# A change to a kernel

A Trainium2 kernel in raw Bass. Each change is traced through the code before it is run; then its result is given, and at the end why.

## The inputs

From the reference program:

~~~python
kernel_name = 'mk_gnn_preln_d1_gnn_r8_954763'
_drawn_inputs = setup_inputs
def setup_inputs(seed: int=0):
    np.random.seed(seed)
    _w = jnp.asarray
    def _rec_inputs():
        import jax
        import jax.numpy as jnp
        _gk = jax.random.key(seed)
        x = -0.000202 + 1 * jax.random.normal(jax.random.fold_in(_gk, 1), (12500, 128), jnp.float32)
        src = jax.random.randint(jax.random.fold_in(_gk, 2), (400000,), 0, 12500, jnp.int32)
        dst = jax.random.randint(jax.random.fold_in(_gk, 3), (400000,), 0, 12500, jnp.int32)
        _o = jnp.argsort(dst, stable=True)
        src = src[_o]
        dst = dst[_o]
        return (x, src, dst)
    x, src, dst = _rec_inputs()
    def _L0_gnn_setup():
        import jax, jax.numpy as jnp
        import numpy as np
        N_NODES = 6250
        N_EDGES = 100000
        DIM = 128
        BN_EPS = 1e-05
        key = jax.random.key(seed)
        ks = jax.random.split(key, 12)
        d = DIM
        s = 1.0 / np.sqrt(d)
        x = jax.random.normal(ks[0], (N_NODES, d), dtype=jnp.float32)
        edge_index = jax.random.randint(ks[1], (2, N_EDGES), 0, N_NODES, dtype=jnp.int64)
        W_msg = jax.random.uniform(ks[2], (d, d), jnp.float32, -s, s)
        b_msg = jax.random.uniform(ks[3], (d,), jnp.float32, -s, s)
        sa = 1.0 / np.sqrt(2 * d)
        W_att = jax.random.uniform(ks[4], (2 * d, 1), jnp.float32, -sa, sa)
        b_att = jax.random.uniform(ks[5], (1,), jnp.float32, -sa, sa)
        W_ih = jax.random.uniform(ks[6], (3 * d, d), jnp.float32, -s, s)
        b_ih = jax.random.uniform(ks[7], (3 * d,), jnp.float32, -s, s)
        W_hh = jax.random.uniform(ks[8], (3 * d, d), jnp.float32, -s, s)
        b_hh = jax.random.uniform(ks[9], (3 * d,), jnp.float32, -s, s)
        gamma = jnp.ones((d,), jnp.float32)
        beta = jnp.zeros((d,), jnp.float32)
        return {'x': x, 'edge_index': edge_index, 'W_msg': W_msg, 'b_msg': b_msg, 'W_att': W_att, 'b_att': b_att, 'W_ih': W_ih, 'b_ih': b_ih, 'W_hh': W_hh, 'b_hh': b_hh, 'gamma': gamma, 'beta': beta}
    _L0_gnn_all = _L0_gnn_setup()
    _L0_gnn_in = {k: v for k, v in _L0_gnn_all.items() if k in ('W_msg', 'b_msg', 'W_att', 'b_att', 'W_ih', 'b_ih', 'W_hh', 'b_hh', 'gamma', 'beta')}
    del _L0_gnn_all
    return {'x': x, 'src': src, 'dst': dst, 'L0_gnn_W_msg': _L0_gnn_in['W_msg'], 'L0_gnn_b_msg': _L0_gnn_in['b_msg'], 'L0_gnn_W_att': _L0_gnn_in['W_att'], 'L0_gnn_b_att': _L0_gnn_in['b_att'], 'L0_gnn_W_ih': _L0_gnn_in['W_ih'], 'L0_gnn_b_ih': _L0_gnn_in['b_ih'], 'L0_gnn_W_hh': _L0_gnn_in['W_hh'], 'L0_gnn_b_hh': _L0_gnn_in['b_hh'], 'L0_gnn_gamma': _L0_gnn_in['gamma'], 'L0_gnn_beta': _L0_gnn_in['beta']}
def setup_inputs(seed=0):
    import zlib
    import numpy as np
    out = dict(_drawn_inputs(seed))
    spreads = {'L0_gnn_gamma': (1.0, 0.2), 'L0_gnn_beta': (0.0, 0.1)}
    factors = {'L0_gnn_b_ih': 4.688, 'L0_gnn_b_hh': 4.889}
    for name, (base, spread) in spreads.items():
        noise = np.random.default_rng([zlib.crc32(name.encode()), seed]).standard_normal(out[name].shape)
        drawn = base * np.exp(spread * noise) if base else spread * noise
        out[name] = jnp.asarray(drawn.astype(out[name].dtype))
    for name, factor in factors.items():
        out[name] = (out[name] * factor).astype(out[name].dtype)
    return out
~~~

## The kernel

This version passes the check below. Parts that the changes do not touch are left out, as marked.

~~~python
from contextlib import ExitStack
import concourse.bass as bass
from concourse import mybir
F32 = mybir.dt.float32
I32 = mybir.dt.int32
U32 = mybir.dt.uint32
ALU = mybir.AluOpType
ACT = mybir.ActivationFunctionType
# ... lines 9 to 15 stand in the diff
EPS = 1e-5
BOUNDED = "node ids and counts of blocks: 0 to the number of nodes by their definition"
def up(n, m):
# ... lines 19 to 24 stand in the diff
    return (turn, b - k) if b >= k else (turn - 1, b - k + PER_TURN)
def wait_reuse(engine, semaphore, times):
    if not (isinstance(times, int) and times == 0):
        engine.wait_ge(semaphore, times)
def gnn_program(nc, x, src, dst, W_msg, b_msg, W_att, b_att, W_ih, b_ih, W_hh, b_hh, gamma, beta, out):
    NODES, D = x.shape
    EDGES = src.shape[0]
    assert D == P and EDGES % P == 0
    TILES = EDGES // P
    ROWS = next(r for r in range(P, 0, -1) if TILES % r == 0)
    COLS = TILES // ROWS
    STEPS = up(TILES, SLOTS)
    TURNS = STEPS // SLOTS
    EXTRA = up((NODES - 1) // P, SLOTS)
# ... lines 39 to 45 stand in the diff
    LAST = NODES - (CHUNKS - 1) * CHUNK
    FULL_TURNS = (CHUNKS - 1) // PER_TURN
# ... lines 48 to 53 stand in the diff
    ex_starts_dram = nc.dram_tensor("extra_starts", (EXTRA, 1), I32, kind="Internal").ap()
    def width_of(c):
        return LAST if isinstance(c, int) and c == CHUNKS - 1 else CHUNK
    with ExitStack() as ctx:
        def sb(name, shape, dt=F32):
            return ctx.enter_context(nc.sbuf_tensor(name, shape, dt))
        def sem(name):
            return ctx.enter_context(nc.semaphore(name))
        def sems(name, n):
            return [sem(f"{name}{i}") for i in range(n)]
        ident = sb("ident", [P, P])
        ones = sb("ones", [P, P])
        before = sb("before", [P, P])
        lane = sb("lane", [P, P])
        lane_p = sb("lane_p", [P, 1])
        eps = sb("eps", [P, 1])
        w_table = sb("w_table", [P, ROW])
        w_att_dst = sb("w_att_dst", [P, 1])
        w_att_dst_wide = sb("w_att_dst_wide", [P, P])
# ... lines 73 to 80 left out
        src_cols = sb("src_cols", [P, STEPS + EXTRA + SLOTS])
        dst_cols = sb("dst_cols", [P, STEPS + EXTRA])
        records = sb("records", [1, TURNS + EXTRA_TURNS, REC], I32)
        agg = sb("agg", [P, PAD])
        region = sb("region", [P, max(PAD, CHUNKS * CHUNK)])
        dst_score = region[:, 0:PAD]
# ... lines 87 to 103 left out
        xbuf = sb("xbuf", [P, 4, TPC, P])
        zbuf = sb("zbuf", [P, 2, TPC, P])
        hbuf = sb("hbuf", [P, 2, CHUNK])
        rows_out = sb("rows_out", [P, 2, TPC, ROW])
        stats = sb("stats", [P, 2, TPC, 6])
        mv = sb("mv", [P, 2, TPC, 2])
        std = sb("std", [P, 2, TPC])
        rstd = sb("rstd", [P, 2, TPC])
        edge_int = sb("edge_int", [ROWS, 4, 2, P], I32)
# ... lines 113 to 120 stand in the diff
        t_blk = sb("t_blk", [P, P])
        n_blk = sb("n_blk", [P, P])
        bn_all = sb("bn_all", [P, BLOCKS, 6])
        bn_mv = sb("bn_mv", [P, 2])
        bn = sb("bn", [P, 4])
# ... lines 126 to 134 stand in the diff
        firsts_loaded = sem("firsts_loaded")
        records_loaded = sem("records_loaded")
        consts_made = sem("consts_made")
        waits_passed = sem("waits_passed")
        wide_made = sem("wide_made")
# ... lines 140 to 145 left out
        agg_zeroed = sem("agg_zeroed")
        x_loaded = sems("x_loaded", 4)
        edges_loaded = sems("edges_loaded", 4)
        stats_done = sems("stats_done", 2)
# ... lines 150 to 156 stand in the diff
        score_summed = sem("score_summed")
        rows_done = sems("rows_done", 2)
        score_done = sem("score_done")
        table_stored = sems("table_stored", 2)
        h_stored = sems("h_stored", 2)
# ... lines 162 to 174 stand in the diff
        ex_counts_summed = sem("ex_counts_summed")
# ... lines 176 to 182 left out
        ex_idx_first = sem("ex_idx_first")
# ... lines 184 to 191 left out
        d_done = sem("d_done")
# ... lines 193 to 199 stand in the diff
        y_turned = sems("y_turned", 2)
        o_done = sems("o_done", 4)
        o_stored = sems("o_stored", 4)
        def record(turn, engine):
            _, values = nc.values_load_multi_w_load_instructions(
                records[0:1, bass.ds(turn, 1), 0:SLOTS + 1].rearrange("o t r -> o (t r)"), engines=[engine],
                min_val=0, max_val=NODES, skip_runtime_bounds_check_because=BOUNDED)
            return values
# ... lines 208 to 215 left out
        @block.sync
# ... lines 217 to 223 stand in the diff
                else:
                    for j, n in tiles_of(LAST):
                        sp.dma_start(xbuf[0:n, b, j, :], x[c * CHUNK + j * P:c * CHUNK + j * P + n, :]
                                     ).then_inc(x_loaded[b], 16)
# ... lines 228 to 234 left out
            def store_h(turn, b):
                c = PER_TURN * turn + b
                sp.wait_ge(h_done[b % 2], uses(turn, b, 2) + 1)
                sp.dma_start(hT_dram[:, bass.ds(c * CHUNK, width_of(c))], hbuf[:, b % 2, 0:width_of(c)]
                             ).then_inc(h_stored[b % 2], 16)
            def store_rows(turn, b):
                c = PER_TURN * turn + b
                sp.wait_ge(rows_done[b % 2], uses(turn, b, 2) + 1)
                if width_of(c) == CHUNK:
                    sp.dma_start(table[bass.ds(c * CHUNK, CHUNK), :].rearrange("(t p) d -> p t d", p=P),
                                 rows_out[:, b % 2, :, :]).then_inc(table_stored[b % 2], 16)
                else:
                    for j, n in tiles_of(LAST):
                        sp.dma_start(table[c * CHUNK + j * P:c * CHUNK + j * P + n, :],
                                     rows_out[0:n, b % 2, j, :]).then_inc(table_stored[b % 2], 16)
# ... lines 250 to 264 stand in the diff
                    load_edges(0, b)
            sp.dma_start(w_table[:, 0:D], W_msg).then_inc(table_consts, 16)
            sp.dma_start(w_table[:, D:ROW], W_att[0:D, :]).then_inc(table_consts, 16)
            sp.dma_start(w_att_dst[:, :], W_att[D:2 * D, :]).then_inc(table_consts, 16)
# ... lines 269 to 275 left out
            whole = TILES // SLOTS
# ... lines 277 to 290 left out
            for g in range(3):
                sp.dma_start(b_gates[:, g:g + 1], b_ih[g * P:(g + 1) * P].rearrange("(d o) -> d o", o=1)
                             ).then_inc(gru_consts, 16)
                sp.dma_start(b_gates[:, 3 + g:4 + g], b_hh[g * P:(g + 1) * P].rearrange("(d o) -> d o", o=1)
# ... lines 295 to 301 stand in the diff
                sp.wait_ge(ex_made, 1)
# ... lines 303 to 306 left out
            sp.wait_ge(h_stored[0], 16 * (CHUNKS // 2 + 1))
            sp.wait_ge(h_stored[1], 16 * (CHUNKS // 2))
# ... lines 309 to 331 left out
        def _(pool):
# ... lines 333 to 337 left out
            nc.gpsimd.iota(lane_p[:, :], [[0, 1]], base=0, channel_multiplier=1,
                           allow_small_or_imprecise_dtypes=True).then_inc(consts_made, 1)
            pool.wait_ge(consts_made, 5)
            nc.gpsimd.affine_select(out=ident[:, :], in_=ones[:, :], compare_op=ALU.is_equal, fill=0.0, base=0,
                                    pattern=[[1, P]], channel_multiplier=-1).then_inc(consts_made, 1)
            nc.gpsimd.affine_select(out=before[:, :], in_=ones[:, :], compare_op=ALU.is_gt, fill=0.0, base=0,
                                    pattern=[[1, P]], channel_multiplier=-1).then_inc(consts_made, 1)
# ... lines 345 to 365 stand in the diff
                    row_ring[:, j, :], None, table,
                    bass.IndirectOffsetOnAxis(ap=idx_ring[:, j:j + 1], axis=0)).then_inc(gathered[j], 16)
# ... lines 368 to 380 stand in the diff
            pool.wait_ge(more_totalled, 2)
            with any_extra(pool, ENGINE.Pool):
                pool.wait_ge(ex_idx_made, 1)
                for i, edges in enumerate((src, dst)):
                    nc.gpsimd.indirect_dma_start(
                        ex_int[0:EXTRA, i, :], None, edges.rearrange("(t e) -> t e", e=P),
                        bass.IndirectOffsetOnAxis(ap=ex_idx[0:EXTRA, :], axis=0)).then_inc(ex_gathered, 16)
                pool.wait_ge(ex_idx_first, SLOTS)
                with pool.Fori(TURNS, TURNS + EXTRA_TURNS) as turn:
                    steps(turn)
        @block.scalar
        def _(act):
            def iteration(turn, b):
# ... lines 394 to 429 stand in the diff
                iteration(0, b)
# ... lines 431 to 451 stand in the diff
                                     ).then_inc(r_done, 1)
                nc.scalar.activation(z_blk[:, 0:w], ps[:, 7, Z_SUM][:, 0:w], ACT.Sigmoid, bias=b_rz[:, 1:2]
                                     ).then_inc(z_gate_done, 1)
            def gru_n(c, w):
                act.wait_ge(u_done, c + 1)
                nc.scalar.activation(n_blk[:, 0:w], t_blk[:, 0:w], ACT.Tanh, bias=b_gates[:, 2:3]).then_inc(n_done, 1)
# ... lines 458 to 474 stand in the diff
            with any_extra(act, ENGINE.Activation):
                act.wait_ge(ex_kept, 1)
                for j in range(SLOTS):
                    nc.scalar.copy(idx_ring[:, j:j + 1], src_cols[:, STEPS + j:STEPS + j + 1]).then_inc(ex_idx_first, 1)
                act.wait_ge(ex_records, 16)
                with act.Fori(TURNS, TURNS + EXTRA_TURNS) as turn:
                    starts = record(turn, ENGINE.Activation)
# ... lines 482 to 498 stand in the diff
            gru_rz(BLOCKS - 1, LAST_BLOCK)
            gru_n(BLOCKS - 1, LAST_BLOCK)
            act.wait_ge(bn_line, 1)
            nc.scalar.activation(bn[:, 0:1], bn_mv[:, 1:2], ACT.Sqrt, bias=eps[:, 0:1]).then_inc(bn_std, 1)
            act.wait_ge(bn_line, 5)
            def scale_step(turn, b):
# ... lines 505 to 507 left out
                nc.scalar.activation(hbuf[:, r, 0:w], agg[:, bass.ds(c * CHUNK, w)], ACT.Identity,
                                     bias=bn[:, 3:4], scale=bn[:, 2:3]).then_inc(y_done[r], 1)
# ... lines 510 to 516 left out
        def _(dve):
# ... lines 518 to 521 left out
                dve.wait_ge(dve_line, line[0])
# ... lines 523 to 538 stand in the diff
                        last = nc.vector.bn_aggr(mv[0:n, r, j, :], stats[0:n, r, j, :])
# ... lines 540 to 556 stand in the diff
                                rows_out[:, r, 2 * half:2 * half + 2, :],
                                ps[:, 2 + 2 * r + half, :].rearrange("p (t d) -> p t d", t=2)[:, :, 0:ROW],
                                b_table[:, :].unsqueeze(1).broadcast_to((P, 2, ROW)), ALU.add)
                    else:
                        for j, n in tiles_of(LAST):
# ... lines 562 to 571 stand in the diff
                                    ).then_inc(wide_made, 1)
            for b in range(1, PER_TURN):
                iteration(0, b)
# ... lines 575 to 581 stand in the diff
            link(nc.vector.tensor_scalar(more_i[:, :], more_i[:, :], P.bit_length() - 1, None, ALU.arith_shift_right))
            link(nc.vector.tensor_copy(more_f[:, :], more_i[:, :]))
            nc.vector.tensor_reduce(more_row[:, :], more_f[:, :], AX_X, ALU.add).then_inc(more_counted, 1)
# ... lines 585 to 595 left out
            nc.vector.tensor_tensor(b_rz[:, :], b_gates[:, 0:2], b_gates[:, 3:5], ALU.add).then_inc(gates_kept, 1)
            for g in range(2):
                dve.wait_ge(gates_turned, g + 1)
                nc.vector.tensor_copy(gates[:, 3 * g:3 * g + 3, :],
# ... lines 600 to 618 stand in the diff
                nc.vector.scalar_tensor_tensor(out=t_blk[:, 0:w], in0=ps[:, 7, H_N][:, 0:w], scalar=b_gates[:, 5:6],
                                               in1=r_blk[:, 0:w], op0=ALU.add, op1=ALU.mult).then_inc(t_done, 1)
# ... lines 621 to 623 left out
            def gru_new(c, w):
                dve.wait_ge(n_done, c + 1)
                dve.wait_ge(h_loaded, 16 * (c + 1))
                new = agg[:, bass.ds(c * P, w)]
                nc.vector.tensor_tensor(t_blk[:, 0:w], h_blk[:, 0:w], n_blk[:, 0:w], ALU.subtract).then_inc(d_done, 1)
                dve.wait_ge(d_done, c + 1)
                nc.vector.tensor_tensor(t_blk[:, 0:w], z_blk[:, 0:w], t_blk[:, 0:w], ALU.mult).then_inc(e_done, 1)
                dve.wait_ge(e_done, c + 1)
                nc.vector.tensor_tensor(new, n_blk[:, 0:w], t_blk[:, 0:w], ALU.add).then_inc(new_done, 1)
                dve.wait_ge(new_done, c + 1)
                nc.vector.bn_stats(bn_all[:, bass.ds(c, 1), :].rearrange("p o s -> p (o s)"), new
                                   ).then_inc(block_free, 1)
            blocks_through = dve.alloc_register("dve_blocks_through")
            dve.reg_mov(blocks_through, 0)
# ... lines 638 to 662 stand in the diff
                dve.wait_ge(prefix_summed, 1)
                link(nc.vector.tensor_copy(row_before[:, :], ps[0:ROWS, 7, 0:1]))
                link(nc.vector.tensor_scalar(more_sum[:, :], more_sum[:, :], row_before[:, 0:1], None, ALU.add))
# ... lines 666 to 717 left out
            def out_step(turn, b):
# ... lines 719 to 721 left out
                if width_of(c) == CHUNK:
                    last = nc.vector.tensor_tensor(xbuf[:, b, :, :], ps[:, r, :].rearrange("p (t d) -> p t d", d=D),
                                                   x_again[:, bass.ds(c * TPC, TPC), :], ALU.add)
                else:
                    for j, n in tiles_of(LAST):
# ... lines 727 to 734 stand in the diff
                for b in range(PER_TURN):
# ... lines 736 to 738 left out
        def _(pe):
# ... lines 740 to 770 stand in the diff
            for b in range(1, PER_TURN):
                iteration(0, b)
# ... lines 773 to 779 stand in the diff
            pe.wait_ge(rows_done[0], CHUNKS // 2 + 1)
            pe.wait_ge(rows_done[1], CHUNKS // 2)
# ... lines 782 to 785 left out
            for g in range(2):
                for i in range(3):
                    last = nc.tensor.transpose(ps[:, 5 + g, i * P:(i + 1) * P], gates_nat[:, 3 * g + i, :], ident[:, :])
                last.then_inc(gates_turned, 1)
            pe.wait_ge(gates_kept, 3)
            pe.wait_ge(more_totalled, 2)
# ... lines 792 to 802 stand in the diff
                pe.wait_ge(block_free, c + 1)
                a, h = agg[:, bass.ds(c * P, w)], h_blk[:, 0:w]
# ... lines 805 to 807 left out
                nc.tensor.matmul(ps[:, 7, H_N][:, 0:w], gates[:, 5, :], h, start=True, stop=True)
                nc.tensor.matmul(ps[:, 7, I_N][:, 0:w], gates[:, 2, :], a, start=True, stop=True
# ... lines 810 to 818 stand in the diff
                for j in range(SLOTS):
# ... lines 820 to 826 stand in the diff
                pe.wait_ge(prefix_made, 1)
                nc.tensor.matmul(ps[0:ROWS, 7, 0:1], before[0:ROWS, 0:ROWS], more_sum[:, COLS - 1:COLS],
# ... lines 829 to 834 left out
                for i in range(2):
                    last = nc.tensor.transpose(ps[:, 6, i * P:i * P + EXTRA], ex_f[0:EXTRA, i, :],
# ... lines 837 to 878 left out
~~~

## The check

Each version is built for the chip and then run in the instruction-level simulator with its race detector on. The run must end, and the outputs must be finite and agree with the reference within bounds. A version can fail by a data race, a semaphore race, a deadlock, NaN or inf, wrong values, a read of memory that it has not written, or a refusal by the build. The simulator fills memory that was never written with NaN and refuses most reads of bytes that still belong to an earlier tile.

## Change 1, to the kernel above

~~~diff
--- before.py
+++ after.py
@@ -9,7 +9,9 @@
 AX_X = mybir.AxisListType.X
 ENGINE = mybir.EngineType
 P = 128
-SLOTS = 8
+SLOTS = 16
+RING = 4
+LAG = 2
 CHUNK = 512
 TPC = CHUNK // P
 PER_TURN = 4
@@ -19,6 +21,8 @@
     return -(-n // m) * m
 def tiles_of(width):
     return [(j, min(P, width - j * P)) for j in range(-(-width // P))]
+def earlier(turn, j, k):
+    return (j - k, turn + 1) if j >= k else (j - k + SLOTS, turn)
 def uses(turn, b, ring):
     return turn * (PER_TURN // ring) + b // ring
 def back(turn, b, k):
@@ -39,7 +43,7 @@
     EXTRA_TURNS = EXTRA // SLOTS
     assert EXTRA <= P and 0 < TILES % SLOTS
     ROW = D + 1
-    REC = 12
+    REC = SLOTS + 4
     READY = SLOTS
     PAD = NODES + P
     CHUNKS = -(-NODES // CHUNK)
@@ -48,6 +52,7 @@
     assert (CHUNKS - 1) % PER_TURN == 0 and FULL_TURNS > 1
     assert COLS == CHUNKS
     BLOCKS = -(-NODES // P)
+    X_PARTS = CHUNKS // 5
     LAST_BLOCK = NODES - (BLOCKS - 1) * P
     table = nc.dram_tensor("node_table", (NODES, ROW), F32, kind="Internal").ap()
     hT_dram = nc.dram_tensor("hT_spill", (P, NODES), F32, kind="Internal").ap()
@@ -113,8 +118,8 @@
         edge_f = sb("edge_f", [ROWS, 2, 2, P])
         idx_ring = sb("idx_ring", [P, SLOTS], U32)
         row_ring = sb("row_ring", [P, SLOTS, ROW])
-        gate_ring = sb("gate_ring", [P, SLOTS, P])
-        mask_ring = sb("mask_ring", [P, SLOTS, P])
+        gate_ring = sb("gate_ring", [P, RING, P])
+        mask_ring = sb("mask_ring", [P, RING, P])
         h_blk = sb("h_blk", [P, P])
         r_blk = sb("r_blk", [P, P])
         z_blk = sb("z_blk", [P, P])
@@ -126,9 +131,8 @@
         ps = ctx.enter_context(nc.psum_tensor("ps", [P, 8, 512], F32))
         def ps_rows(b, j):
             return ps[:, 2 + 2 * b + j // 2, (j % 2) * 256:(j % 2) * 256 + ROW]
-        BANKS = 4
         def ps_slot(j):
-            return ps[:, j % BANKS, 0:P]
+            return ps[:, j % RING, 0:P]
         R_SUM, Z_SUM, I_N, H_N = (slice(g * P, (g + 1) * P) for g in range(4))
         table_consts = sem("table_consts")
         gru_consts = sem("gru_consts")
@@ -150,7 +154,8 @@
         mv_done = sems("mv_done", 2)
         std_done = sems("std_done", 2)
         rstd_done = sems("rstd_done", 2)
-        z_done = sems("z_done", 4)
+        z_first_done = sems("z_first_done", 4)
+        z_rest_done = sems("z_rest_done", 4)
         z_turned = sems("z_turned", 2)
         h_done = sems("h_done", 2)
         rows_summed = sems("rows_summed", 2)
@@ -162,13 +167,12 @@
         edges_made = sems("edges_made", 2)
         edges_turned = sem("edges_turned")
         edges_kept = sem("edges_kept")
-        idx_first = sem("idx_first")
-        idx_ready = sems("idx_ready", SLOTS)
+        idx_ready = sems("idx_ready", SLOTS // RING)
         gathered = sems("gathered", SLOTS)
-        gate_ready = sems("gate_ready", SLOTS)
         mask_ready = sems("mask_ready", SLOTS)
         summed = sems("summed", SLOTS)
-        added = sems("added", SLOTS)
+        gates_ready = sem("gates_ready")
+        steps_added = sem("steps_added")
         prefix_made = sem("prefix_made")
         prefix_summed = sem("prefix_summed")
         ex_counted = sem("ex_counted")
@@ -193,7 +197,7 @@
         e_done = sem("e_done")
         new_done = sem("new_done")
         agg_complete = sem("agg_complete")
-        x_back = sems("x_back", CHUNKS // 5)
+        x_back = sem("x_back")
         bn_line = sem("bn_line")
         bn_std = sem("bn_std")
         y_done = sems("y_done", 2)
@@ -217,7 +221,8 @@
         def _(sp):
             def load_x(turn, b):
                 c = PER_TURN * turn + b
-                wait_reuse(sp, z_done[b], turn)
+                wait_reuse(sp, z_first_done[b], turn)
+                wait_reuse(sp, z_rest_done[b], turn)
                 if width_of(c) == CHUNK:
                     sp.dma_start(xbuf[:, b, :, :], x[bass.ds(c * CHUNK, CHUNK), :].rearrange("(t p) d -> p t d", p=P)
                                  ).then_inc(x_loaded[b], 16)
@@ -250,15 +255,14 @@
             def iteration(turn, b):
                 c = PER_TURN * turn + b
                 known = isinstance(turn, int)
-                if not known or c + 3 < CHUNKS:
-                    ahead = (turn, b + 3) if b + 3 < PER_TURN else (turn + 1, b + 3 - PER_TURN)
-                    load_x(*ahead)
-                if not known or 0 <= c - 1 < CHUNKS:
-                    store_h(*back(turn, b, 1))
                 if not known or c + 2 < CHUNKS:
                     load_edges(*((turn, b + 2) if b + 2 < PER_TURN else (turn + 1, b + 2 - PER_TURN)))
+                if not known or c + 3 < CHUNKS:
+                    load_x(*((turn, b + 3) if b + 3 < PER_TURN else (turn + 1, b + 3 - PER_TURN)))
                 if not known or 0 <= c - 2 < CHUNKS:
-                    store_rows(*back(turn, b, 2))
+                    store_h(*back(turn, b, 2))
+                if not known or 0 <= c - 3 < CHUNKS:
+                    store_rows(*back(turn, b, 3))
             for b in range(3):
                 load_x(0, b)
                 if b < 2:
@@ -295,7 +299,7 @@
                              ).then_inc(gru_consts, 16)
             sp.dma_start(gamma_c[:, :], gamma.rearrange("(d o) -> d o", o=1)).then_inc(gru_consts, 16)
             sp.dma_start(beta_c[:, :], beta.rearrange("(d o) -> d o", o=1)).then_inc(gru_consts, 16)
-            for c in range(CHUNKS - 1 - PER_TURN, CHUNKS + 2):
+            for c in range(CHUNKS - 1 - PER_TURN, CHUNKS + 3):
                 iteration(c // PER_TURN, c % PER_TURN)
             sp.wait_ge(more_totalled, 2)
             with any_extra(sp, ENGINE.SP):
@@ -345,21 +349,33 @@
             nc.gpsimd.memset(src_cols[:, TILES:], 0.0).then_inc(consts_made, 1)
             nc.gpsimd.memset(dst_cols[:, TILES:], -1.0).then_inc(consts_made, 1)
             nc.gpsimd.memset(records[:, TURNS - 1:, :], NODES).then_inc(consts_made, 1)
-            def normalise(turn, b):
-                c = PER_TURN * turn + b
-                pool.wait_ge(rstd_done[b % 2], uses(turn, b, 2) + 1)
-                wait_reuse(pool, z_turned[b % 2], uses(turn, b, 2))
-                pool.sem_inc(waits_passed, 1)
-                for j, n in tiles_of(width_of(c)):
-                    last = nc.gpsimd.tensor_scalar(zbuf[0:n, b % 2, j, :], xbuf[0:n, b, j, :], mv[0:n, b % 2, j, 0:1],
-                                                   rstd[0:n, b % 2, j:j + 1], ALU.subtract, ALU.mult)
-                last.then_inc(z_done[b], 1)
+            def iteration(turn, b):
+                c = PER_TURN * turn + b
+                known = isinstance(turn, int)
+                if not known or c < CHUNKS:
+                    pool.wait_ge(edges_loaded[b], 32 * (turn + 1))
+                    wait_reuse(pool, edges_turned, max(c - 1, 0) if known else c - 1)
+                    pool.sem_inc(waits_passed, 1)
+                    nc.gpsimd.tensor_copy(edge_f[:, b % 2, 0, :], edge_int[:, b, 0, :])
+                    nc.gpsimd.tensor_scalar(edge_f[:, b % 2, 1, :], edge_int[:, b, 1, :], edge_int[:, b, 1, 0:1], None,
+                                            ALU.subtract).then_inc(edges_made[b % 2], 1)
+                    width = CHUNK if width_of(c) == CHUNK else PAD - (CHUNKS - 1) * CHUNK
+                    nc.gpsimd.memset(agg[:, bass.ds(c * CHUNK, width)], 0.0).then_inc(agg_zeroed, 1)
+                if not known or 0 <= c - 1 < CHUNKS:
+                    t1, b1 = back(turn, b, 1)
+                    r1, n = b1 % 2, tiles_of(width_of(c - 1))[0][1]
+                    pool.wait_ge(rstd_done[r1], uses(t1, b1, 2) + 1)
+                    wait_reuse(pool, z_turned[r1], uses(t1, b1, 2))
+                    pool.sem_inc(waits_passed, 1)
+                    nc.gpsimd.tensor_scalar(zbuf[0:n, r1, 0, :], xbuf[0:n, b1, 0, :], mv[0:n, r1, 0, 0:1],
+                                            rstd[0:n, r1, 0:1], ALU.subtract, ALU.mult).then_inc(z_first_done[b1], 1)
             for b in range(PER_TURN):
-                normalise(0, b)
+                iteration(0, b)
             with pool.Fori(1, FULL_TURNS) as turn:
                 for b in range(PER_TURN):
-                    normalise(turn, b)
-            normalise(FULL_TURNS, 0)
+                    iteration(turn, b)
+            for b in range(2):
+                iteration(FULL_TURNS, b)
             last_stores = 16 * (CHUNKS // 2 + len(tiles_of(LAST)))
             def gather(j):
                 nc.gpsimd.indirect_dma_start(
@@ -368,13 +384,13 @@
             def steps(turn):
                 for j in range(SLOTS):
                     pool.wait_ge(table_stored[0], last_stores)
-                    pool.wait_ge(idx_ready[j], turn)
+                    pool.wait_ge(idx_ready[j // RING], turn + 1)
                     pool.wait_ge(summed[j], turn)
                     gather(j)
             pool.wait_ge(table_stored[0], last_stores)
             pool.wait_ge(table_stored[1], 16 * (CHUNKS // 2))
             for j in range(SLOTS):
-                pool.wait_ge(idx_first, j + 1)
+                pool.wait_ge(idx_ready[j // RING], 1)
                 gather(j)
             with pool.Fori(1, TURNS) as turn:
                 steps(turn)
@@ -394,36 +410,32 @@
                 c = PER_TURN * turn + b
                 known = isinstance(turn, int)
                 r = b % 2
-                if not known or c < CHUNKS:
-                    n = len(tiles_of(width_of(c)))
-                    act.wait_ge(mv_done[r], uses(turn, b, 2) + 1)
-                    nc.scalar.activation(std[:, r, 0:n], mv[:, r, 0:n, 1], ACT.Sqrt, bias=eps[:, 0:1]
-                                         ).then_inc(std_done[r], 1)
                 if not known or 0 <= c - 2 < CHUNKS:
-                    d, w = c - 2, width_of(c - 2)
+                    w = width_of(c - 2)
+                    act.wait_ge(z_turned[r], uses(turn, b, 2))
+                    if not known or c >= 4:
+                        act.wait_ge(h_stored[r], 16 * (uses(turn, b, 2) - 1))
+                        act.wait_ge(rows_summed[r], uses(turn, b, 2) - 1)
+                    nc.scalar.activation(hbuf[:, r, 0:w], ps[:, r, 0:w], ACT.Relu).then_inc(h_done[r], 1)
+                if not known or 0 <= c - 3 < CHUNKS:
+                    d, w = c - 3, width_of(c - 3)
                     act.wait_ge(score_summed, d + 1)
                     nc.scalar.activation(dst_score[:, bass.ds(d * CHUNK, w)], ps[:, 6, 0:w], ACT.Identity,
                                          bias=b_att_all[:, 0:1]).then_inc(score_done, 1)
+                if not known or 0 <= c - 2 < CHUNKS:
+                    d = c - 2
                     act.wait_ge(edges_turned, d + 1)
                     for i, cols in enumerate((src_cols, dst_cols)):
                         last = nc.scalar.copy(cols[:, 0:TILES].rearrange("e (p c) -> e c p", c=COLS)[:, bass.ds(d, 1), :],
                                               ps[:, 7, i * P:i * P + ROWS].unsqueeze(1))
                     last.then_inc(edges_kept, 1)
                 if not known or c < CHUNKS:
-                    w = width_of(c)
-                    act.wait_ge(z_turned[r], uses(turn, b, 2) + 1)
+                    n = len(tiles_of(width_of(c)))
+                    act.wait_ge(mv_done[r], uses(turn, b, 2) + 1)
                     if not known or c >= 2:
-                        act.wait_ge(h_stored[r], 16 * uses(turn, b, 2))
-                        act.wait_ge(rows_summed[r], uses(turn, b, 2))
-                    nc.scalar.activation(hbuf[:, r, 0:w], ps[:, r, 0:w], ACT.Relu).then_inc(h_done[r], 1)
-                    piece = CHUNK if w == CHUNK else PAD - (CHUNKS - 1) * CHUNK
-                    if piece == CHUNK:
-                        nc.scalar.mul(agg[:, bass.ds(c * CHUNK, CHUNK)].rearrange("p (t d) -> p t d", d=P),
-                                      ones[:, :].unsqueeze(1).broadcast_to((P, TPC, P)), 0.0).then_inc(agg_zeroed, 1)
-                    else:
-                        for a in range(c * CHUNK, PAD, P):
-                            last = nc.scalar.mul(agg[:, a:min(a + P, PAD)], ones[:, 0:min(P, PAD - a)], 0.0)
-                        last.then_inc(agg_zeroed, 1)
+                        act.wait_ge(rstd_done[r], uses(turn, b, 2))
+                    nc.scalar.activation(std[:, r, 0:n], mv[:, r, 0:n, 1], ACT.Sqrt, bias=eps[:, 0:1]
+                                         ).then_inc(std_done[r], 1)
             act.wait_ge(consts_made, 10)
             act.wait_ge(table_consts, 16 * 5)
             for b in range(PER_TURN):
@@ -431,21 +443,25 @@
             with act.Fori(1, FULL_TURNS) as turn:
                 for b in range(PER_TURN):
                     iteration(turn, b)
-            for b in range(3):
+            for b in range(PER_TURN):
                 iteration(FULL_TURNS, b)
             nc.scalar.mul(dst_score[:, NODES:PAD], ones[:, 0:PAD - NODES], 0.0).then_inc(score_done, 1)
             act.wait_ge(edges_kept, COLS)
-            for j in range(SLOTS):
-                nc.scalar.copy(idx_ring[:, j:j + 1], src_cols[:, j:j + 1]).then_inc(idx_first, 1)
+            for q in range(SLOTS // RING):
+                nc.scalar.copy(idx_ring[:, q * RING:(q + 1) * RING], src_cols[:, q * RING:(q + 1) * RING]
+                               ).then_inc(idx_ready[q], 1)
             act.wait_ge(records_made, 1)
             act.wait_ge(score_done, CHUNKS + 1)
             def gate(turn, j, start):
                 act.wait_ge(gathered[j], 16 * (turn + 1))
-                nc.scalar.copy(idx_ring[:, j:j + 1], src_cols[:, bass.ds((turn + 1) * SLOTS + j, 1)]
-                               ).then_inc(idx_ready[j], 1)
-                wait_reuse(act, mask_ready[j], turn)
-                nc.scalar.activation(gate_ring[:, j, :], dst_score[:, bass.ds(start, P)], ACT.Sigmoid,
-                                     bias=row_ring[:, j, D:ROW]).then_inc(gate_ready[j], 1)
+                if j % RING == RING - 1:
+                    first = j + 1 - RING
+                    nc.scalar.copy(idx_ring[:, first:j + 1], src_cols[:, bass.ds((turn + 1) * SLOTS + first, RING)]
+                                   ).then_inc(idx_ready[j // RING], 1)
+                k, times = earlier(turn, j, RING)
+                wait_reuse(act, mask_ready[k], times)
+                nc.scalar.activation(gate_ring[:, j % RING, :], dst_score[:, bass.ds(start, P)], ACT.Sigmoid,
+                                     bias=row_ring[:, j, D:ROW]).then_inc(gates_ready, 1)
             def gru_rz(c, w):
                 act.wait_ge(gru_summed, c + 1)
                 nc.scalar.activation(r_blk[:, 0:w], ps[:, 7, R_SUM][:, 0:w], ACT.Sigmoid, bias=b_rz[:, 0:1]
@@ -458,17 +474,14 @@
             blocks_through = act.alloc_register("act_blocks_through")
             act.reg_mov(blocks_through, 0)
             act.wait_ge(gates_kept, 3)
-            starts = record(0, ENGINE.Activation)
-            for j in range(SLOTS):
-                gate(0, j, starts[j])
-            with act.Fori(1, TURNS) as turn:
+            with act.Fori(0, TURNS) as turn:
                 starts = record(turn, ENGINE.Activation)
                 for j in range(SLOTS):
                     gate(turn, j, starts[j])
-                    if j == 4:
+                    if j == SLOTS // 2 - 2:
                         with act.If_lt(blocks_through, starts[READY]):
                             gru_rz(act.snap(blocks_through, min_val=0, max_val=BLOCKS - 2), P)
-                    if j == 6:
+                    if j == SLOTS // 2 + 2:
                         with act.If_lt(blocks_through, starts[READY]):
                             gru_n(act.snap(blocks_through, min_val=0, max_val=BLOCKS - 2), P)
                             act.reg_add(blocks_through, blocks_through, 1)
@@ -482,17 +495,17 @@
                     for j in range(SLOTS):
                         gate(turn, j, starts[j])
             act.wait_ge(agg_complete, 1)
-            for k in range(len(x_back)):
+            for k in range(X_PARTS):
                 a = k * 5 * CHUNK
                 if a + 5 * CHUNK <= NODES:
                     act.dma_start(x_again[:, k * 5 * TPC:(k + 1) * 5 * TPC, :],
-                                  x[a:a + 5 * CHUNK, :].rearrange("(t p) d -> p t d", p=P)).then_inc(x_back[k], 32)
+                                  x[a:a + 5 * CHUNK, :].rearrange("(t p) d -> p t d", p=P)).then_inc(x_back, 16)
                 else:
                     whole = NODES // P
                     act.dma_start(x_again[:, k * 5 * TPC:whole, :],
-                                  x[a:whole * P, :].rearrange("(t p) d -> p t d", p=P)).then_inc(x_back[k], 16)
+                                  x[a:whole * P, :].rearrange("(t p) d -> p t d", p=P)).then_inc(x_back, 16)
                     act.dma_start(x_again[0:NODES - whole * P, whole, :], x[whole * P:NODES, :]
-                                  ).then_inc(x_back[k], 16)
+                                  ).then_inc(x_back, 16)
             with act.Fori(act.snap(blocks_through, min_val=0, max_val=BLOCKS - 2), BLOCKS - 1) as c:
                 gru_rz(c, P)
                 gru_n(c, P)
@@ -523,16 +536,15 @@
             def iteration(turn, b):
                 c = PER_TURN * turn + b
                 known = isinstance(turn, int)
-                r = b % 2
                 if not known or c < CHUNKS:
-                    tiles = tiles_of(width_of(c))
+                    tiles, r = tiles_of(width_of(c)), b % 2
                     dve.wait_ge(x_loaded[b], 16 * (turn + (1 if width_of(c) == CHUNK else len(tiles))))
                     for j, n in tiles:
                         last = nc.vector.bn_stats(stats[0:n, r, j, :], xbuf[0:n, b, j, :])
                     last.then_inc(stats_done[r], 1)
                     if not known or c >= 2:
                         t2, b2 = back(turn, b, 2)
-                        dve.wait_ge(z_done[b2], t2 + 1)
+                        dve.wait_ge(z_first_done[b2], t2 + 1)
                     dve.wait_ge(stats_done[r], uses(turn, b, 2) + 1)
                     dve.sem_inc(waits_passed, 1)
                     for j, n in tiles:
@@ -540,17 +552,24 @@
                     last.then_inc(mv_done[r], 1)
                 if not known or 0 <= c - 1 < CHUNKS:
                     t1, b1 = back(turn, b, 1)
-                    r1 = b1 % 2
-                    dve.wait_ge(edges_loaded[b1], 32 * (t1 + 1))
-                    wait_reuse(dve, edges_turned, max(c - 2, 0) if known else c - 2)
-                    nc.vector.tensor_copy(edge_f[:, r1, 0, :], edge_int[:, b1, 0, :])
-                    nc.vector.tensor_scalar(edge_f[:, r1, 1, :], edge_int[:, b1, 1, :], edge_int[:, b1, 1, 0:1], None,
-                                            ALU.subtract).then_inc(edges_made[r1], 1)
-                if not known or 0 <= c - 2 < CHUNKS:
-                    d = c - 2
-                    dve.wait_ge(rows_summed[r], uses(turn, b, 2))
+                    r1, tiles = b1 % 2, tiles_of(width_of(c - 1))
+                    dve.wait_ge(std_done[r1], uses(t1, b1, 2) + 1)
+                    nc.vector.reciprocal(rstd[:, r1, 0:len(tiles)], std[:, r1, 0:len(tiles)]
+                                         ).then_inc(rstd_done[r1], 1)
+                    dve.wait_ge(rstd_done[r1], uses(t1, b1, 2) + 1)
+                    wait_reuse(dve, z_turned[r1], uses(t1, b1, 2))
+                    dve.sem_inc(waits_passed, 1)
+                    for j, n in tiles[1:]:
+                        last = nc.vector.tensor_scalar(zbuf[0:n, r1, j, :], xbuf[0:n, b1, j, :],
+                                                       mv[0:n, r1, j, 0:1], rstd[0:n, r1, j:j + 1],
+                                                       ALU.subtract, ALU.mult)
+                    last.then_inc(z_rest_done[b1], 1)
+                if not known or 0 <= c - 3 < CHUNKS:
+                    t3, b3 = back(turn, b, 3)
+                    d, r = c - 3, b3 % 2
+                    dve.wait_ge(rows_summed[r], uses(t3, b3, 2) + 1)
                     if not known or d >= 2:
-                        dve.wait_ge(table_stored[r], 16 * (uses(turn, b, 2) - 1))
+                        dve.wait_ge(table_stored[r], 16 * uses(t3, b3, 2))
                     if width_of(d) == CHUNK:
                         for half in range(2):
                             last = nc.vector.tensor_tensor(
@@ -562,10 +581,6 @@
                             last = nc.vector.tensor_tensor(rows_out[0:n, r, j, :], ps_rows(r, j)[0:n, :],
                                                            b_table[0:n, :], ALU.add)
                     last.then_inc(rows_done[r], 1)
-                if not known or c < CHUNKS:
-                    n = len(tiles_of(width_of(c)))
-                    dve.wait_ge(std_done[r], uses(turn, b, 2) + 1)
-                    nc.vector.reciprocal(rstd[:, r, 0:n], std[:, r, 0:n]).then_inc(rstd_done[r], 1)
             iteration(0, 0)
             dve.wait_ge(table_consts, 16 * 5)
             nc.vector.tensor_scalar(w_att_dst_wide[:, :], ones[:, :], w_att_dst[:, 0:1], None, ALU.mult
@@ -575,7 +590,7 @@
             with dve.Fori(1, FULL_TURNS) as turn:
                 for b in range(PER_TURN):
                     iteration(turn, b)
-            for b in range(3):
+            for b in range(PER_TURN):
                 iteration(FULL_TURNS, b)
             dve.wait_ge(firsts_loaded, 32)
             link(nc.vector.tensor_tensor(more_i[:, :], last_i[:, :], first_i[:, :], ALU.subtract))
@@ -600,19 +615,17 @@
                                       ps[:, 5 + g, 0:3 * P].rearrange("p (g d) -> p g d", d=P)).then_inc(gates_kept, 1)
             nc.vector.memset(bn[:, 0:4], 0.0).then_inc(block_free, 1)
             def mask(turn, j):
-                dve.wait_ge(gate_ready[j], turn + 1)
-                wait_reuse(dve, summed[j], turn)
+                dve.wait_ge(gates_ready, turn * SLOTS + (j + 1))
+                k, times = earlier(turn, j, RING)
+                wait_reuse(dve, summed[k], times)
                 nc.vector.scalar_tensor_tensor(
-                    out=mask_ring[:, j, :], in0=lane[:, :], scalar=dst_cols[:, bass.ds(turn * SLOTS + j, 1)],
-                    in1=gate_ring[:, j, :], op0=ALU.is_equal, op1=ALU.mult).then_inc(mask_ready[j], 1)
+                    out=mask_ring[:, j % RING, :], in0=lane[:, :], scalar=dst_cols[:, bass.ds(turn * SLOTS + j, 1)],
+                    in1=gate_ring[:, j % RING, :], op0=ALU.is_equal, op1=ALU.mult).then_inc(mask_ready[j], 1)
             def add(turn, j, start):
                 dve.wait_ge(summed[j], turn + 1)
-                if j:
-                    dve.wait_ge(added[j - 1], turn + 1)
-                else:
-                    wait_reuse(dve, added[SLOTS - 1], turn)
+                dve.wait_ge(steps_added, turn * SLOTS + j)
                 window = agg[:, bass.ds(start, P)]
-                nc.vector.tensor_tensor(window, ps_slot(j), window, ALU.add).then_inc(added[j], 1)
+                nc.vector.tensor_tensor(window, ps_slot(j), window, ALU.add).then_inc(steps_added, 1)
             def gru_tu(c, w):
                 dve.wait_ge(r_done, c + 1)
                 dve.wait_ge(z_gate_done, c + 1)
@@ -638,25 +651,21 @@
             dve.wait_ge(agg_zeroed, CHUNKS)
             dve.wait_ge(edges_kept, COLS)
             dve.wait_ge(records_made, 1)
-            starts = record(0, ENGINE.DVE)
-            for j in range(SLOTS):
-                mask(0, j)
-                if j:
-                    add(0, j - 1, starts[j - 1])
-            add(0, SLOTS - 1, starts[SLOTS - 1])
-            with dve.Fori(1, TURNS) as turn:
+            with dve.Fori(0, TURNS) as turn:
                 starts = record(turn, ENGINE.DVE)
                 for j in range(SLOTS):
                     mask(turn, j)
-                    if j:
-                        add(turn, j - 1, starts[j - 1])
-                    if j == 5:
+                    if j >= LAG:
+                        add(turn, j - LAG, starts[j - LAG])
+                    if j == SLOTS // 2:
                         with dve.If_lt(blocks_through, starts[READY]):
                             gru_tu(dve.snap(blocks_through, min_val=0, max_val=BLOCKS - 2), P)
-                add(turn, SLOTS - 1, starts[SLOTS - 1])
-                with dve.If_lt(blocks_through, starts[READY]):
-                    gru_new(dve.snap(blocks_through, min_val=0, max_val=BLOCKS - 2), P)
-                    dve.reg_add(blocks_through, blocks_through, 1)
+                    if j == SLOTS // 2 + 4:
+                        with dve.If_lt(blocks_through, starts[READY]):
+                            gru_new(dve.snap(blocks_through, min_val=0, max_val=BLOCKS - 2), P)
+                            dve.reg_add(blocks_through, blocks_through, 1)
+                for j in range(SLOTS - LAG, SLOTS):
+                    add(turn, j, starts[j])
             with any_extra(dve, ENGINE.DVE):
                 nc.vector.tensor_tensor_scan(more_sum[:, :], ones[0:ROWS, 0:COLS], more_f[:, :], 0.0, ALU.mult, ALU.add
                                              ).then_inc(prefix_made, 1)
@@ -727,8 +736,7 @@
                         last = nc.vector.tensor_tensor(xbuf[0:n, b, j, :], ps[0:n, r, j * P:(j + 1) * P],
                                                        x_again[0:n, c * TPC + j, :], ALU.add)
                 last.then_inc(o_done[b], 1)
-            for k in range(len(x_back)):
-                dve.wait_ge(x_back[k], 32)
+            dve.wait_ge(x_back, 16 * (X_PARTS + 1))
             for b in range(PER_TURN):
                 out_step(0, b)
             with dve.Fori(1, FULL_TURNS) as turn:
@@ -740,31 +748,35 @@
             def iteration(turn, b):
                 c = PER_TURN * turn + b
                 known = isinstance(turn, int)
-                r = b % 2
-                if not known or c < CHUNKS:
-                    pe.wait_ge(z_done[b], turn + 1)
-                    wait_reuse(pe, h_done[r], uses(turn, b, 2))
-                    for j, n in tiles_of(width_of(c)):
-                        last = nc.tensor.transpose(ps[:, r, j * P:j * P + n], zbuf[0:n, r, j, :], ident[0:n, 0:n])
-                    last.then_inc(z_turned[r], 1)
+                t1, b1 = back(turn, b, 1)
+                t2, b2 = back(turn, b, 2)
                 if not known or 0 <= c - 1 < CHUNKS:
-                    t1, b1 = back(turn, b, 1)
-                    d, r1, w = c - 1, b1 % 2, width_of(c - 1)
+                    r1 = b1 % 2
+                    pe.wait_ge(z_first_done[b1], t1 + 1)
+                    pe.wait_ge(z_rest_done[b1], t1 + 1)
+                    wait_reuse(pe, h_done[r1], uses(t1, b1, 2))
+                    for j, n in tiles_of(width_of(c - 1)):
+                        last = nc.tensor.transpose(ps[:, r1, j * P:j * P + n], zbuf[0:n, r1, j, :], ident[0:n, 0:n])
+                    last.then_inc(z_turned[r1], 1)
+                if not known or 0 <= c - 2 < CHUNKS:
+                    r2, w = b2 % 2, width_of(c - 2)
+                    pe.wait_ge(h_done[r2], uses(t2, b2, 2) + 1)
+                    wait_reuse(pe, score_done, c - 2)
+                    nc.tensor.matmul(ps[:, 6, 0:w], w_att_dst_wide[:, :], hbuf[:, r2, 0:w],
+                                     start=True, stop=True).then_inc(score_summed, 1)
+                if not known or 0 <= c - 1 < CHUNKS:
                     pe.wait_ge(edges_made[r1], uses(t1, b1, 2) + 1)
-                    wait_reuse(pe, edges_kept, d)
+                    wait_reuse(pe, edges_kept, c - 1)
                     for i in range(2):
                         last = nc.tensor.transpose(ps[:, 7, i * P:i * P + ROWS], edge_f[:, r1, i, :],
                                                    ident[0:ROWS, 0:ROWS])
                     last.then_inc(edges_turned, 1)
-                    pe.wait_ge(h_done[r1], uses(t1, b1, 2) + 1)
-                    wait_reuse(pe, score_done, d)
-                    nc.tensor.matmul(ps[:, 6, 0:w], w_att_dst_wide[:, :], hbuf[:, r1, 0:w],
-                                     start=True, stop=True).then_inc(score_summed, 1)
-                    wait_reuse(pe, rows_done[r1], uses(t1, b1, 2))
+                if not known or 0 <= c - 2 < CHUNKS:
+                    wait_reuse(pe, rows_done[r2], uses(t2, b2, 2))
                     for j, n in tiles_of(w):
-                        last = nc.tensor.matmul(ps_rows(r1, j)[0:n, :], hbuf[:, r1, j * P:j * P + n], w_table[:, :],
+                        last = nc.tensor.matmul(ps_rows(r2, j)[0:n, :], hbuf[:, r2, j * P:j * P + n], w_table[:, :],
                                                 start=True, stop=True)
-                    last.then_inc(rows_summed[r1], 1)
+                    last.then_inc(rows_summed[r2], 1)
             pe.wait_ge(consts_made, 10)
             iteration(0, 0)
             pe.wait_ge(wide_made, 1)
@@ -773,7 +785,7 @@
             with pe.Fori(1, FULL_TURNS) as turn:
                 for b in range(PER_TURN):
                     iteration(turn, b)
-            for b in range(2):
+            for b in range(3):
                 iteration(FULL_TURNS, b)
             pe.wait_ge(edges_kept, COLS)
             pe.wait_ge(score_done, CHUNKS)
@@ -792,11 +804,11 @@
             pe.wait_ge(records_made, 1)
             def scatter(turn, j):
                 pe.wait_ge(mask_ready[j], turn + 1)
-                if j >= BANKS:
-                    pe.wait_ge(added[j - BANKS], turn + 1)
+                if j >= RING:
+                    pe.wait_ge(steps_added, turn * SLOTS + (j + 1 - RING))
                 else:
-                    wait_reuse(pe, added[j - BANKS + SLOTS], turn)
-                nc.tensor.matmul(ps_slot(j), row_ring[:, j, 0:D], mask_ring[:, j, :],
+                    pe.wait_ge(steps_added, (turn - 1) * SLOTS + (j + 1 - RING + SLOTS))
+                nc.tensor.matmul(ps_slot(j), row_ring[:, j, 0:D], mask_ring[:, j % RING, :],
                                  start=True, stop=True).then_inc(summed[j], 1)
             def gru(c, w):
                 pe.wait_ge(h_loaded, 16 * (c + 1))
@@ -810,9 +822,7 @@
                                  ).then_inc(gru_summed, 1)
             blocks_through = pe.alloc_register("pe_blocks_through")
             pe.reg_mov(blocks_through, 0)
-            for j in range(SLOTS):
-                scatter(0, j)
-            with pe.Fori(1, TURNS) as turn:
+            with pe.Fori(0, TURNS) as turn:
                 _, (complete,) = nc.values_load_multi_w_load_instructions(
                     records[0:1, bass.ds(turn, 1), READY:READY + 1].rearrange("o t r -> o (t r)"),
                     engines=[ENGINE.PE], min_val=0, max_val=NODES, skip_runtime_bounds_check_because=BOUNDED)
@@ -820,7 +830,7 @@
                     scatter(turn, j)
                     if j == 1:
                         with pe.If_lt(blocks_through, complete):
-                            pe.wait_ge(added[SLOTS - 1], turn)
+                            pe.wait_ge(steps_added, turn * SLOTS)
                             gru(pe.snap(blocks_through, min_val=0, max_val=BLOCKS - 2), P)
                             pe.reg_add(blocks_through, blocks_through, 1)
             with any_extra(pe, ENGINE.PE):
~~~

### Trace

1. The hunks, in order.
 - `SLOTS` 8→16; new `RING` 4, `LAG` 2, `earlier`; `REC` 20; `X_PARTS`.
 - `gate_ring` and `mask_ring` shrink to 4 slots; `ps_slot` uses banks 0–3 by `RING`.
 - Semaphores: `z_done` splits in two, `idx_ready` has one per four slots, `gates_ready` and `steps_added` become single counters, `x_back` becomes one.
 - SP: order and lag of loads and stores, range to `CHUNKS + 3`.
 - Pool takes over edge conversion and agg zeroing, and keeps z tile 0. DVE does the reciprocal and z tiles 1–3, and rows at lag 3.
 - ACT: relu at lag 2, score at lag 3, idx copies in fours.
 - PE: lags 1 and 2. Main loops start at turn 0; GRU parts move.

2. Sizes. NODES 12500, TILES 3125, ROWS 125, COLS = CHUNKS = 25, LAST 212 (tiles of 128 and 84), FULL_TURNS 6. STEPS becomes 3136, TURNS 196, EXTRA 112 and EXTRA_TURNS 7. The asserts hold: 112 <= 128 and 3125 % 16 = 5. SBUF per partition: `row_ring` +4128 B, the two rings −4096, `records` 19392→16240, small growth in `src_cols`, `dst_cols` and `idx_ring`. The sum of the printed buffers falls.

3. Chunk pipeline, Pool and DVE. Pool at c waits `edges_turned` >= c−1, so chunk c−2 has left `edge_f[:, c%2]`. `zbuf` tile 0 and tiles 1–3 are separate bytes; both writers wait `z_turned[r1]` >= uses(c−1). PE waits both z semaphores before its transposes. For chunk 24, `tiles[1:]` holds one tile of 84, so `last` is set by this loop. `load_x` waits both z counts, covering both xbuf readers.

4. Is `mv` or `rstd` overwritten early? `bn_aggr` for c waits `z_first_done` of c−2, which follows `rstd_done`, `std_done` and hence ACT's read. DVE's own z reads of c−2 were issued before its `bn_stats` of c, whose `stats_done` count DVE waits for before `bn_aggr`. The reciprocal of c−1 overwrites c−3, whose Pool reader was awaited at iteration c−1. ACT's `std` write waits `rstd_done` >= uses(c). DVE's read of its own rstd has `dve.wait_ge(rstd_done[r1], uses(t1, b1, 2) + 1)`, and its own mv data reached it through `mv_done`, ACT and `std_done`. Those lines order everything.

5. ACT relu at c serves chunk c−2. It waits `z_turned[r]` >= uses(c); for c=26 that is 13, and chunk 24 is the 13th even chunk. Reuse of `hbuf` waits for 12 stores and 12 row sums, which is chunk 22. PE: the bank 0/1 rewrite waits `h_done` of c−3, bank 6 waits `score_done` c−2, bank 7 waits `edges_kept` c−1, banks 2–5 wait `rows_done`. PSUM pairs are ordered.

6. Could the new lags form a cycle? Take middle c=10. SP waits z of 9 (Pool and DVE at 10), needing std 9. ACT at 9 needs z_turned 7 (PE at 8), h_stored 5 (SP at 8), rows_summed 5 (PE at 7), score_summed 6 (PE at 8) and edges_turned 7 (PE at 8). PE at 9 needs z 8, h_done 7 (ACT at 9) and score_done for 6 (ACT at 9, before its std). Pool at 10 needs edges loaded by SP at 8 and edges_turned 8 from PE at 9. DVE at 9 needs rows_summed 6 (PE at 8) and table_stored 4 (SP at 7). Every dependency points backward. The reuse wait inside `load_edges` is not printed.

7. Tails: Pool reaches c=25, PE 26, DVE and ACT 27, SP 27. Chunk 24 therefore gets z at 25, relu and matmuls at 26, score and rows at 27, stores at 26 and 27. `agg_zeroed` reaches 25; the last memset is 12628−12288 = 340 columns, to PAD. The zeroing wait on DVE remains.

8. Index ring. Each `idx_ready[q]` starts at 1 and gains one per turn, so Pool's turn t needs t+1: t=1 needs ACT's turn-0 copy. ACT copies four columns only at j%4==3, by which time it has waited all four `gathered`. The last main read ends at 196·16+16 = 3152 columns; the extra loop's ends at 3264, exactly the width of `src_cols`. The extra steps wait `ex_idx_first` as well. `row_ring[j]` is refilled after `summed[j]`, which follows mask and gate.

9. Gate, mask, scatter, add. Gate j waits mask j−4 through `earlier`: j=5 gives (1, turn+1), j=0 gives (12, turn). Mask j waits summed j−4. Scatter j waits 16·turn+j−3 adds, so step j−4 has left the bank. Add j waits 16·turn+j, ordering agg read-modify-writes. DVE adds j−2 after mask j, and adds 14 and 15 at the end. Mask needs only scatter j−4, so no circular wait follows from LAG 2.

10. On turn 0 scatter's wait is (−16)+(j+13): −3, −2, −1, 0 for j=0..3. Is a negative register-held target legal? As a signed comparison it passes at once, which is what empty banks need. An unsigned one would hang PE. The Trainium skill does not say, and no printed line decides it. This stays the main risk.

11. GRU placement. PE at j=1 waits all of the previous turn's adds, `h_loaded` and `block_free`. ACT runs `gru_rz` at j=6, DVE `gru_tu` at 8, ACT `gru_n` at 10, DVE `gru_new` at 12. Mask 8 needs gate 8, after `gru_rz`; `gru_n` needs DVE at 8; `gru_new` needs ACT at 10. The order is acyclic, and each engine compares the same record, incrementing after its last use. Two turns per 128-node block on average keep pace; leftovers go to the tail loop. How READY is filled, for turn 0 and the last turn, is left out.

12. `x_back`: four full parts give 64 and the fifth gives 32, total 96 = 16·6. The wait takes the full total, so partial completions of several DMAs cannot satisfy it.

13. Legality. Pool touches no PSUM in its new work: `edge_f`, `edge_int`, `agg`, `zbuf` are SBUF. Its int32 pointer scalar `edge_int[:, b, 1, 0:1]` is documented for the Vector engine; for GpSimd the Trainium skill does not say. Core k reads only its own partitions. `record` now loads 17 values in one engine; the register limit is unprinted. New semaphores stay modest beside the 256 on the core, of which some are reserved (16+16+16+4 in the slot arrays), though the full list is partly hidden.

14. Weighing. No race, cycle or wrong count follows from the printed lines. The riskiest changed wait is the one before the PSUM slot rewrite by scatter, for j >= 4 `pe.wait_ge(steps_added, turn * SLOTS + (j + 1 - RING))`. The open points are the negative first wait, the int32 scalar on Pool and the register count. A pass is the forecast, with those as the likely ways to lose it.

Verdict before the run: it passes the check (chance of passing: 69 in 100).

### Result

The version failed with a data race.

~~~text
RaceCondition: Single-core race (core 0)
READ(ones) without proper synchronization with prior op WRITE(ones) which is Pool instruction #7, but this READ is only synchronized with Pool instructions through #4.
Prior Instruction I-420 :  PL Memset out=[dt.float32@ones_set:[[128, 128], [1, 128]]] mode=Const constant=1065353216  update:S[consts_made]++1
Current Instruction I-1593 : DVE TensorScalarPtr wait:S[table_consts]>=80 out=[dt.float32@w_att_dst_wide_set:[[128, 128], [1, 128]]] in=[dt.float32@ones_set:[[128, 128], [1, 128]], dt.float32@w_att_dst_set:[[1, 128], [1, 1]]] op0=AluOpType.mult reverse0=False op1=AluOpType.bypass reverse1=False apply_transpose=False is_tensor_scalar_addr=False is_scalar_tensor_tensor=False is_tensor_tensor_scan=False negate_second_output=False  update:S[wide_made]++1
~~~

## Trying a fix

DVE's multiply into `w_att_dst_wide` (I-1593) reads `ones`, written by Pool's memset (I-420), Pool instruction #7. The read is ordered only after Pool instructions through #4; its printed wait, `table_consts` >= 80, covers DMAs alone. In the old code `iteration(0, 0)` on DVE ended with a wait for `std_done[r]`. ACT signals that after `act.wait_ge(consts_made, 10)`, so the constants were ordered through ACT. The change moved that wait and the reciprocal under `0 <= c - 1 < CHUNKS`, which is false at c=0, and the path vanished. A repair must order Pool's write of `ones` before the multiply. A direct wait for 10, as ACT and PE have, does so and leaves the new reciprocal lag alone. The later printed DVE read of `lane` follows the `agg_zeroed` wait on Pool.

~~~diff
--- before.py
+++ after.py
@@ -583,4 +583,5 @@
                     last.then_inc(rows_done[r], 1)
             iteration(0, 0)
+            dve.wait_ge(consts_made, 10)
             dve.wait_ge(table_consts, 16 * 5)
             nc.vector.tensor_scalar(w_att_dst_wide[:, :], ones[:, :], w_att_dst[:, 0:1], None, ALU.mult
~~~

The printed increments after Pool's wait for 5 are two selects and three memsets, so 10 is the full count and covers the write of `ones`. Pool's constants need nothing from DVE in the printed lines, and ACT and PE already wait for 10, so no cycle is likely. The remaining risk is what this early stop hid: the negative register-held target in `scatter` on turn 0, the int32 scalar on Pool, and reuse waits in left-out lines. Chance of passing: 77 in 100.

The patched version stopped with an error in the simulator.

~~~text
ValueError: sem-ge-reg wait on semaphore #209 (steps_added) compares with register PE_tmp_3059 = -3, which the hardware reads as unsigned 4294967293. A wait value must be between 0 and 2147483647.
~~~

### A second try, on top of the first

The first fault is gone: the `ones` race is no longer reported. The run now shows what it hid, the point that step 10 of the trace left open. In `scatter`, a j below `RING` waits for `(turn - 1) * SLOTS + (j + 1 - RING + SLOTS)`. On turn 0 with j=0 that is -16 + 13 = -3, the value in `PE_tmp_3059`. The hardware reads it as 4294967293, which `steps_added` cannot reach; j=1 and j=2 would give -2 and -1. The change set this off by starting the PE loop at turn 0. A repair has to keep that wait's target from going below 0 on turn 0, where the four banks hold no earlier step. Making turn 0 a constant turn on PE does this, and its record load and GRU test stay, to match ACT and DVE. The other printed register targets in loops from 0 never go negative.

~~~diff
--- before.py
+++ after.py
@@ -808,5 +808,5 @@
                 if j >= RING:
                     pe.wait_ge(steps_added, turn * SLOTS + (j + 1 - RING))
-                else:
+                elif not (isinstance(turn, int) and turn == 0):
                     pe.wait_ge(steps_added, (turn - 1) * SLOTS + (j + 1 - RING + SLOTS))
                 nc.tensor.matmul(ps_slot(j), row_ring[:, j, 0:D], mask_ring[:, j % RING, :],
@@ -824,5 +824,5 @@
             blocks_through = pe.alloc_register("pe_blocks_through")
             pe.reg_mov(blocks_through, 0)
-            with pe.Fori(0, TURNS) as turn:
+            def turn_steps(turn):
                 _, (complete,) = nc.values_load_multi_w_load_instructions(
                     records[0:1, bass.ds(turn, 1), READY:READY + 1].rearrange("o t r -> o (t r)"),
@@ -832,7 +832,10 @@
                     if j == 1:
                         with pe.If_lt(blocks_through, complete):
-                            pe.wait_ge(steps_added, turn * SLOTS)
+                            wait_reuse(pe, steps_added, turn * SLOTS)
                             gru(pe.snap(blocks_through, min_val=0, max_val=BLOCKS - 2), P)
                             pe.reg_add(blocks_through, blocks_through, 1)
+            turn_steps(0)
+            with pe.Fori(1, TURNS) as turn:
+                turn_steps(turn)
             with any_extra(pe, ENGINE.PE):
                 pe.wait_ge(prefix_made, 1)
~~~

From turn 1 the smallest target for j below 4 is 13, and on turn 0 steps 4 to 15 wait for the constants 1 to 12, so no target is negative. PE still issues the same matmuls in the same order. The peeled turn adds instructions and one conditional outside a loop, a small build risk. What may still be hidden is the behaviour of the GRU placement, the extra turns or the final phase; they have no fault in the printed lines. Chance of passing: 80 in 100.

The patched version passed the check.

The pass confirms both mends together in the simulator; the patched version was not run on a chip. The patch cures both faults. The wait for 10 asks for more than `ones` needs, since Pool's own wait for 5 already covers that write. Peeling turn 0 on PE takes back that part of the change. Offsetting the `steps_added` counts would be another place. Keeping the GRU test in turn 0 was not tested alone.

## Why change 1 failed

Engines run in parallel and are ordered only through semaphores, as the Trainium skill's architecture page says. Before the change, the `std_done` wait at the end of the first DVE iteration protected the read of `ones`, by way of ACT. A wait on `table_consts` orders DMAs and says nothing of Pool's writes.

The second fault has its own rule, given by the second message: a wait value held in a register is read as unsigned and must be from 0 to 2147483647. Before the change PE ran turn 0 with a constant turn, where `wait_reuse` dropped the wait for `added`, and its loop began at turn 1.

On a chip DVE could read `ones` before the memset lands, spoil `w_att_dst_wide` and with it `dst_score`. The DMA latency may usually hide this, but nothing guarantees it (not run).

The trace in hindsight. Step 4 holds for the buffers that it names, but it left something out. It followed the moved reciprocal only for `std`, `mv` and `rstd`, and closed with "Those lines order everything". It never asked what else the old `std_done` wait in `iteration(0, 0)` ordered. The next DVE instruction, the read of `ones` behind `dve.wait_ge(table_consts, 16 * 5)`, was visited by no step.

Step 14's "No race, cycle or wrong count follows from the printed lines" is therefore false. Step 10 computed the targets −3 to 0 and called the first wait "the main risk". The first message does not concern it, but the second run bore it out: the value is read as unsigned and refused. Step 10 left the point open, so it was a well-placed doubt and not yet a finding; a constant turn 0 would have closed it without an answer.

Step 6 has a slip without effect on its conclusion: it puts the store of h for chunk 5 at "SP at 8", but `store_h(*back(turn, b, 2))` stores chunk 5 in SP's iteration 7. The size, lag and count arithmetic of steps 2, 7, 8 and 12 recounts correctly.

To carry over. When a software-pipeline change moves a wait out of the first iteration, list everything that the wait ordered through other engines, including constants read by the one-off instruction right after that iteration, and find a new semaphore path to each writer. When a peeled turn goes back into the loop, compute each register-held wait target for that turn and keep it from going below 0.
